# A change to a kernel

A Trainium2 kernel in raw Bass. Each change is traced through the code before it is run; then its result is given, and at the end why.

## The inputs

From the reference program:

~~~python
kernel_name = 'mk_gps_d2_gnn_r64_843e61'
~~~

The reference program's inputs, by name, type and shape:

~~~text
x: float32 [128, 768]
src: int32 [2048]
dst: int32 [2048]
L0_gnn_W1: float32 [768, 6144]
L0_gnn_a_src1: float32 [8, 768]
L0_gnn_a_dst1: float32 [8, 768]
L0_gnn_b1: float32 [6144]
L0_gnn_W2: float32 [6144, 768]
L0_gnn_a_src2: float32 [1, 768]
L0_gnn_a_dst2: float32 [1, 768]
L0_gnn_b2: float32 [768]
L0_mix_Wqkv: float32 [2304, 768]
L0_mix_Wp: float32 [768, 768]
L0_mix_bp: float32 [768]
L0_mix_w_q: float32 [12, 64]
L0_mix_w_k: float32 [12, 64]
L0_ffn_w_router: float32 [8, 768]
L0_ffn_expert_bias: float32 [8]
L0_ffn_Wg: float32 [8, 1536, 768]
L0_ffn_Wu: float32 [8, 1536, 768]
L0_ffn_Wd: float32 [8, 768, 1536]
L0_ffn_sg: float32 [1536, 768]
L0_ffn_su: float32 [1536, 768]
L0_ffn_sd: float32 [768, 1536]
L1_gnn_W1: float32 [768, 256]
L1_gnn_a_src1: float32 [4, 64]
L1_gnn_a_dst1: float32 [4, 64]
L1_gnn_b1: float32 [256]
L1_gnn_W2: float32 [256, 256]
L1_gnn_a_src2: float32 [1, 256]
L1_gnn_a_dst2: float32 [1, 256]
L1_gnn_b2: float32 [256]
L1_gnn_Wm1: float32 [256, 256]
L1_gnn_bm1: float32 [256]
L1_gnn_Wm2: float32 [256, 768]
L1_gnn_bm2: float32 [768]
L1_mix_w_qkv: float32 [768, 2304]
L1_mix_w_proj: float32 [768, 768]
L1_mix_b_proj: float32 [768]
L1_ffn_P: float32 [8, 768, 16]
L1_ffn_C: float32 [8, 64, 16]
L1_ffn_W1: float32 [8, 64, 16, 32]
L1_ffn_b1: float32 [8, 64, 32]
L1_ffn_W2: float32 [8, 64, 32, 16]
L1_ffn_b2: float32 [8, 64, 16]
L1_ffn_G1: float32 [128, 256]
L1_ffn_g1b: float32 [256]
L1_ffn_G2: float32 [256, 768]
L1_ffn_g2b: float32 [768]
~~~

## The kernel

This version passes the check below. Parts that the changes do not touch are left out, as marked.

~~~python
from contextlib import ExitStack
import concourse.bass as bass
from concourse import mybir
P = 128
N = 128
D = 768
KD = D // P
HALF = D // 2
SLOT = 3072
R = 6
S = 3
H0 = 8
# ... lines 13 to 26 left out
AX = mybir.AxisListType.X
# ... lines 28 to 38 left out
UNITS = 32
# ... lines 40 to 66 left out
def build(nc, x_d, src_d, dst_d, stream_d, small_d, wqb_d, wk_d, rows_d, ga_d, brow_d, wsm_d, w13_d, out_d):
    with ExitStack() as ctx:
        def sb(name, shape, dt=F32):
            return ctx.enter_context(nc.sbuf_tensor(name, shape, dt))
        def sem(name):
            return ctx.enter_context(nc.semaphore(name))
        ps = ctx.enter_context(nc.psum_tensor("ps", [P, 8, 512], F32))
# ... lines 74 to 82 left out
        ident = sb("ident", [P, P])
# ... lines 84 to 96 left out
        gz = sb("gz", [P, 1536])
# ... lines 98 to 114 left out
        edg = stat[:, 96:128]
        awt = sb("awt", [12, P])
        wkb = gz[:, 384:384 + D]
        zt1, ATs, dg = gz[:, 0:P], gz[:, P:2 * P], gz[:, 2 * P:3 * P]
        hsf = hsb[:].rearrange("p a n -> p (a n)")
        by_t = lambda t: t.bitcast(BF16).rearrange("p (t n) -> p t n", t=8)
        soh = [by_t(hsf[:, 0:512]), by_t(hsf[:, 512:1024])]
        doh = [by_t(hsf[:, 1024:1536]), by_t(yb[:, 0:512])]
        asb = [hsf[:, 0:FB], hsf[:, FB:2 * FB]]
        hhb = [gz[:, 0:FB], gz[:, FB:2 * FB]]
        L1Z, L1D, L1AT = gz[:, 0:512], gz[:, 512:1024], gz[:, 1024:1536]
        gT, gT2 = yb[:, 0:256], yb[:, 256:512]
        fT = yb[:, 512:768]
        xTf = hTs
        a_rows = ((hTs[:], gqm[:]), (pa[:, 0:D], wkb))
        oT5 = qkv[:, D:D + P]
        xT5 = gz[:, 1152:1152 + P]
        yT, k2 = hsb[:, 0, :], hsb[:, 1, :]
        wsm = qkv[:, 0:1024]
        zz, zTs = hsb[:, 1, 0:512], gqm[:, 256:384]
        scs, se, ww = ps[:, 4, :], gz[:, 512:1024], gz[:, 1024:1536]
        def part_of(c, a, n):
            return raw[:, c % R, a:a + n]
        PW, B2, CST = part_of(L1 + 6, FP, D), part_of(L1 + 6, FB2, P), part_of(L1 + 6, FCST, 1)
        CB, G1 = part_of(L1 + 7, FCC, 512), part_of(L1 + 7, FG1, 512)
        W2 = [part_of(L1 + 8, FW2[0], 1024), part_of(L1 + 11, FW2[1], 1024)]
        G2 = part_of(L1 + 11, FG2, 2 * D)
        w1 = [part_of(L1 + 6, 0, 2048), part_of(L1 + 7, 0, 2048), part_of(L1 + 8, 0, 2048), qkv[:, 0:2048]]
        hg = raw[:, (L1 + 9) % R:(L1 + 9) % R + 2, :].rearrange("p s c -> p (s c)")
        wcat, taken = part_of(L1 + 7, 0, 1024), part_of(L1 + 7, 1024, 512)
        whf = whi[:].rearrange("p s c -> p (s c)")
        w_ab = [whf[:, 2048 * p:2048 * (p + 1)] for p in range(4)]
        z_ab = whf[:, 8192:9216]
        wlf = wlo[:].rearrange("p s c -> p (s c)")
        expand, wTs = wlf[:, 0:2048], wlf[:, 2048:3072]
        tail_h, tail_l = (t[:].rearrange("p b n -> p (b n)")[:, 0:FB] for t in (xTh, xTl))
        wTf = eb[:, 0:512]
        sent_to = [part_of(L1 + 8, 512 * i, 512) for i in range(PLACES)]
# ... lines 153 to 158 stand in the diff
        used = sem("used")
        x_in = [sem("x_in_first"), sem("x_in_second")]
        first_in = {c: sem(f"first_in{c}") for c in HALVED}
        pieces_in = [sem("pieces_in0"), sem("pieces_in1")]
        xf_pro_ready = [sem("xf_pro_first"), sem("xf_pro_second")]
        xT5_ready = sem("xT5_ready")
        first_hi = sem("first_hi")
        first_lo = sem("first_lo")
        xf0_ready = sem("xf0_ready")
        cnt_ready = sem("cnt_ready")
        g_out = sem("g_out")
        al_ready = sem("al_ready")
        ffn_out = sem("ffn_out")
        tail_copied = sem("tail_copied")
        tail_ready = sem("tail_ready")
        edges_in = sem("edges_in")
        small_in = sem("small_in")
        wq_in = sem("wq_in")
        wk_in = sem("wk_in")
        brow_in = sem("brow_in")
        row_in = [sem("row_in_even"), sem("row_in_odd")]
        row_free = sem("row_free")
        ga_in = sem("ga_in")
        out_in = sem("out_in")
        pool_chain = sem("pool_chain")
        consts = sem("consts")
        dve_chain = sem("dve_chain")
        onehots = sem("onehots")
        count_out = sem("count_out")
        ln_var = sem("ln_var")
        ln_rstd = sem("ln_rstd")
        xn_ready = sem("xn_ready")
        xT_out = sem("xT_out")
        xTh_ready = sem("xTh_ready")
        xTl_ready = sem("xTl_ready")
        qkv_copied = sem("qkv_copied")
        mix_pe = sem("mix_pe")
        mix_dve = sem("mix_dve")
# ... lines 197 to 231 left out
        hTh_ready = sem("hTh_ready")
        hTl_ready = sem("hTl_ready")
        bias_out = sem("bias_out")
        bias_added = sem("bias_added")
        xf_ready = [sem("xf_first"), sem("xf_second")]
        gh_out = sem("gh_out")
        gh_copied = sem("gh_copied")
        wsm_in = sem("wsm_in")
        w13_in = sem("w13_in")
        block_out = sem("block_out")
        spread4_out = sem("spread4_out")
        AT4_out = sem("AT4_out")
        AT4_copied = sem("AT4_copied")
        agg4_out = sem("agg4_out")
        relu_ready = sem("relu_ready")
        g4_out = sem("g4_out")
        mlp_out = sem("mlp_out")
        squares = sem("squares")
        q_copied = sem("q_copied")
        q_squared = sem("q_squared")
        k_squared = sem("k_squared")
        norms_ready = sem("norms_ready")
        wy_ready = sem("wy_ready")
        y4_ready = sem("y4_ready")
        w1_rounded = sem("w1_rounded")
        w_ab_ready = sem("w_ab_ready")
        z_cleared = sem("z_cleared")
        fold_ready = sem("fold_ready")
        expand_ready = sem("expand_ready")
        zT_out = sem("zT_out")
        zT_copied = sem("zT_copied")
        z_out = sem("z_out")
        zh_ready = sem("zh_ready")
        zz_ready = sem("zz_ready")
        zz_out = sem("zz_out")
        z_ab_ready = sem("z_ab_ready")
        scores_out = sem("scores_out")
        top_ready = sem("top_ready")
        se_ready = sem("se_ready")
# ... lines 271 to 276 stand in the diff
        f_out = sem("f_out")
        f_gelu = sem("f_gelu")
        hid_out = sem("hid_out")
        gelu_done = sem("gelu_done")
        Y_out = sem("Y_out")
        spread_out = sem("spread_out")
        wTf_out = sem("wTf_out")
        wTf_copied = sem("wTf_copied")
        sent_in = [sem(f"sent_in{i}") for i in range(PLACES)]
        weighted = sem("weighted")
        def onehot_of(a):
            return (iota[:].unsqueeze(1).broadcast_to([P, 8, P]), edg[:, a:a + 8].unsqueeze(2).broadcast_to([P, 8, P]))
        def wait(eng, s, v):
            if not (isinstance(v, int) and v <= 0):
                eng.wait_ge(s, v)
        class Chain:
            def __init__(self, eng, s):
                self.eng, self.s, self.base, self.k = eng, s, 0, 0
            def link(self, ins):
                self.k += 1
                ins.then_inc(self.s, 1)
                self.eng.wait_ge(self.s, self.base + self.k)
        block = ctx.enter_context(nc.Block())
        @block.sync
        def _(sp):
            def load(c, k, land_extra=0):
                n = chunk_len(k)
                sp.dma_start(raw[:, k % R, 0:n], stream_d[c, :, 0:n] if isinstance(c, int)
                             else stream_d[bass.ds(c, 1), :, 0:n].rearrange("a p n -> (a p) n")).then_inc(landed[k % R], 16)
            def load_halves(c):
                a = SLOT // 2
                sp.dma_start(raw[:, c % R, 0:a], stream_d[c, :, 0:a]).then_inc(first_in[c], 16)
                sp.dma_start(raw[:, c % R, a:SLOT], stream_d[c, :, a:SLOT]).then_inc(landed[c % R], 16)
            for half in range(2):
                sp.dma_start(xres[:, half * HALF:(half + 1) * HALF], x_d[:, half * HALF:(half + 1) * HALF]).then_inc(x_in[half], 16)
            for i in range(3):
                sp.dma_start(raw[:, 0, i * PIECE:(i + 1) * PIECE], stream_d[0, :, i * PIECE:(i + 1) * PIECE]).then_inc(
                    pieces_in[i] if i < 2 else landed[0], 16)
                if i == 0:
# ... lines 316 to 387 left out
            for i, u in enumerate(SENT):
# ... lines 389 to 392 left out
                sp.dma_start(sent_to[i % PLACES], rows.unsqueeze(1).broadcast_to([4, 32, 512])).then_inc(sent_in[i % PLACES], 16)
# ... lines 394 to 398 left out
        def _(pool):
            ch = Chain(pool, pool_chain)
            ch.link(nc.gpsimd.memset(ident[:], 0.0))
            nc.gpsimd.affine_select(out=ident[:], in_=ident[:], compare_op=ALU.not_equal, fill=1.0, base=0,
# ... lines 403 to 423 left out
        def _(act):
# ... lines 425 to 432 left out
            def copy(out, in_, s):
                nc.scalar.activation(out, in_, ACT.Copy).then_inc(s, 1)
            def xT_hi(n):
                for half in range(2):
                    act.wait_ge(xT_out, 2 * n - 1 + half)
                    copy(xTh[:, 3 * half:3 * half + 3, :].rearrange("p b n -> p (b n)"), ps[:, 2 + half, 0:HALF], xTh_ready)
            def xT_first(n):
                act.wait_ge(xT_out, 2 * n - 1)
                copy(xTf[:, 0:HALF], ps[:, 2, 0:HALF], xf_ready[0])
            def x_copy(n, b0):
                for half in range(2):
                    act.wait_ge(stats_read, 2 * n - 3 + half)
                    copy(xres[:, half * HALF:(half + 1) * HALF], ps[:, b0 + half, 0:HALF], x_copied)
            def qkv_copy(i, bank):
                act.wait_ge(used, i + 1)
                n = 512 if i < 4 else 256
                copy(qkv[:, 512 * i:512 * i + n], ps[:, bank, 0:n], qkv_copied)
            def mix_softmax(n):
                act.wait_ge(mix_dve, n)
                nc.scalar.activation(awt[:], ps[0:12, 5, 128:256], ACT.Exp, bias=mst[0:12, 1:2], scale=0.125,
                                     accum_out=mst[0:12, 2:3]).then_inc(mix_act, 1)
            def h_copy(h, d, part, s, v):
# ... lines 455 to 457 left out
                copy(hsb[:, d, 512 * part:512 * part + n], ps[:, part, 0:n], h_copied)
            def soft_exp(n):
                act.wait_ge(score_ready, n)
                nc.scalar.activation(zt1, zt1, ACT.Exp, bias=nm[:, 0:1]).then_inc(exp_done, 1)
            def AT_copy(n):
                act.wait_ge(AT_out, n)
                copy(ATs, ps[:, 4, 128:256], AT_copied)
            def hT_copy(h):
                act.wait_ge(hT_out, h + 1)
                wait(act, al_out, h)
                copy(hTs[:, 0:512], ps[:, 7, :], hT_copied)
                copy(hTs[:, 512:768], ps[:, 4, 256:512], hT_copied)
            def elu_exp(n):
                wait(act, oTl_ready, n - 1)
                for bank in range(2):
                    act.wait_ge(agg_out if bank else agg_first, n)
                    for f, to in ((ACT.Exp, eb), (ACT.Relu, yb)):
# ... lines 475 to 489 left out
            def hi_half(c, half):
# ... lines 491 to 496 left out
                copy(whi[:, c % S, a], raw[:, c % R, a], hi_ready if half else first_hi)
# ... lines 498 to 501 left out
            copy(xTf[:, 0:HALF], ps[:, 2, 0:HALF], xf_pro_ready[0])
            for half in range(2):
                act.wait_ge(xf_pro_ready[half], 1)
                copy(xTh[:, 3 * half:3 * half + 3, :].rearrange("p b n -> p (b n)"), ps[:, 2 + half, 0:HALF], xTh_ready)
            act.wait_ge(landed[0], 16)
            copy(whi[:, 0, 2 * PIECE:SLOT], raw[:, 0, 2 * PIECE:SLOT], hi_ready)
            copy(xT5, xTf[:, 5 * P:D], xT5_ready)
# ... lines 509 to 522 left out
            copy(mixa, ps[:, 5, 256:268], mix_act)
# ... lines 524 to 531 left out
            copy(mixa, ps[:, 5, 256:268], mix_act)
# ... lines 533 to 537 left out
            copy(whi[:, 10 % S, halves2[1]], raw[:, 10 % R, halves2[1]], hi_ready)
# ... lines 539 to 561 left out
            copy(xTh[:].rearrange("p b n -> p (b n)")[:, 0:512], ps[:, 7, :], mix_act)
            copy(xTh[:].rearrange("p b n -> p (b n)")[:, 512:768], ps[:, 2, 0:256], mix_act)
# ... lines 564 to 582 left out
            copy(hsb[:, 0, 0:HALF], ps[:, 5, 0:HALF], g_copied)
            his(32)
            act.wait_ge(al_ready, 1)
            copy(hsb[:, 0, HALF:D], ps[:, 6, 0:HALF], g_copied)
# ... lines 587 to 591 left out
            copy(whi[:, 33 % S, halves2[1]], raw[:, 33 % R, halves2[1]], hi_ready)
            xT_hi(2)
            for half in range(2):
                act.wait_ge(xTl_ready, 3 + half)
                copy(xTf[:, half * HALF:(half + 1) * HALF], ps[:, 2 + half, 0:HALF], xf0_ready)
            his(34)
            act.wait_ge(rscore, 1)
            nc.scalar.activation(stat[:, 128:136], stat[:, 128:136], ACT.Exp, bias=nm[:, 0:1],
# ... lines 600 to 604 left out
            def hT_hi(j, free):
                act.wait_ge(T_out, j + 1)
                act.wait_ge(used, free)
                copy(oTh[:, 0:FB], ps[:, 4, :], hTh_ready)
# ... lines 609 to 626 left out
            copy(tail_h, ps[:, 4, :], tail_copied)
# ... lines 628 to 632 left out
            def q_square(bank, n, at, done):
                act.wait_ge(block_out, done)
                copy(yT[:, at:at + n], ps[:, bank, 0:n], q_copied)
# ... lines 636 to 639 left out
            def w1_round(p):
# ... lines 641 to 644 left out
                copy(w_ab[p], w1[p], w1_rounded)
            x_copy(3, 5)
            xT_first(3)
            act.wait_ge(gh_out, 1)
            copy(gqm[:, 0:256], ps[:, 5, 0:256], gh_copied)
            act.wait_ge(score_ready, 10)
            for h in range(4):
                nc.scalar.activation(L1Z[:, h * P:(h + 1) * P], L1Z[:, h * P:(h + 1) * P], ACT.Exp,
                                     bias=nm[:, h:h + 1]).then_inc(exp_done, 1)
            q_square(0, 512, 0, 4)
            q_square(1, 256, 512, 6)
            act.wait_ge(AT4_out, 1)
            copy(L1AT, ps[:, 6, :], AT4_copied)
            relu2(gT, 0, "gb1", agg4_out, 1)
            w1_round(0)
            act.wait_ge(g4_out, 1)
            copy(gqm[:, 256:512], ps[:, 5, 256:512], gh_copied)
            w1_round(1)
            act.wait_ge(score_ready, 11)
            nc.scalar.activation(L1Z[:, 0:P], L1Z[:, 0:P], ACT.Exp, bias=nm[:, 0:1]).then_inc(exp_done, 1)
            k_square(2, 512, 0, 10)
            act.wait_ge(AT4_out, 2)
            copy(L1AT[:, 0:P], ps[:, 6, 0:P], AT4_copied)
            k_square(3, 256, 512, 12)
            relu2(gT, 0, "gb2", agg4_out, 2)
            w1_round(2)
            relu2(gT2, 256, "bm1", mlp_out, 1)
            act.wait_ge(fold_ready, 1)
            copy(expand.rearrange("p (m h) -> p m h", h=32), fold.unsqueeze(2).broadcast_to([P, 64, 32]), expand_ready)
            w1_round(3)
            x_copy(4, 2)
            xT_first(4)
            act.wait_ge(z_out, 1)
            z3 = ps[:, 0, 0:P].rearrange("p (s r) -> p s r", r=16)
            zz4 = zz.rearrange("p (s q r) -> p s q r", s=8, q=4)
            for q in (0, 2):
                copy(zz4[:, :, q, :].bitcast(F32R), z3, zh_ready)
            act.wait_ge(zz_out, 1)
            act.wait_ge(z_cleared, 1)
            for half in range(2):
# ... lines 685 to 692 stand in the diff
                act.wait_ge(hid_out, u + 1)
# ... lines 694 to 711 stand in the diff
                                     bias=sm("fg1b")[:, b:b + 1]).then_inc(f_gelu, 1)
        @block.vector
        def _(dve):
            ch = Chain(dve, dve_chain)
            link = ch.link
            V = nc.vector
            def lo(c, k, n=None):
                n = n or split_len(k)
                dve.wait_ge(hi_ready, c + 1)
                V.tensor_tensor(wlo[:, k % S, 0:n], raw[:, k % R, 0:n], whi[:, k % S, 0:n].bitcast(F32),
                                ALU.subtract).then_inc(lo_ready, 1)
            def los(c):
                lo(c, c)
            def stats_half(half):
                return V.bn_stats(bst[:, 6 * half:6 * half + 6], xres[:, half * HALF:(half + 1) * HALF])
            def bank_stats(n, b0, s, v):
                for half in range(2):
                    dve.wait_ge(s, v + half)
                    V.bn_stats(bst[:, 6 * half:6 * half + 6], ps[:, b0 + half, 0:HALF]).then_inc(stats_read, 1)
                dve.wait_ge(stats_read, 2 * n - 2)
            def layernorm(n):
                link(V.bn_aggr(mv, bst))
                V.tensor_scalar(veps, mv[:, 1:2], EPS, None, ALU.add).then_inc(ln_var, 1)
                dve.wait_ge(ln_rstd, n)
                for half in range(2):
                    a = slice(half * HALF, (half + 1) * HALF)
                    wait(dve, x_copied, 2 * n - 3 + half if n > 1 else 0)
                    V.tensor_scalar(xn[:, a], xres[:, a], mv[:, 0:1], rstd, ALU.subtract, ALU.mult).then_inc(xn_ready, 1)
            def xT_lo(n):
                for half in range(2):
                    dve.wait_ge(xTh_ready, 2 * n - 1 + half)
                    b3 = slice(3 * half, 3 * half + 3)
                    V.tensor_tensor(xTl[:, b3, :].rearrange("p b n -> p (b n)"), ps[:, 2 + half, 0:HALF],
                                    xTh[:, b3, :].bitcast(F32).rearrange("p b n -> p (b n)"),
                                    ALU.subtract).then_inc(xTl_ready, 1)
            def xT_second(n):
                dve.wait_ge(xT_out, 2 * n)
                V.tensor_copy(xTf[:, HALF:D], ps[:, 3, 0:HALF]).then_inc(xf_ready[1], 1)
            def add_bias(n, b0):
                dve.wait_ge(bias_out, n)
                V.tensor_tensor(xres[:].rearrange("p (a n) -> p a n", a=2), ps[:, b0:b0 + 2, 0:HALF],
                                xres[:].rearrange("p (a n) -> p a n", a=2), ALU.add).then_inc(bias_added, 1)
# ... lines 754 to 758 left out
            def lo_part(c, half):
                dve.wait_ge(hi_ready, c + 1)
                a = slice(half * (SLOT // 2), (half + 1) * (SLOT // 2))
                return V.tensor_tensor(wlo[:, c % S, a], raw[:, c % R, a], whi[:, c % S, a].bitcast(F32), ALU.subtract)
            def lo_half(c, half):
# ... lines 764 to 768 left out
                V.tensor_tensor(wlo[:, c % S, a], raw[:, c % R, a], whi[:, c % S, a].bitcast(F32),
                                ALU.subtract).then_inc(lo_ready if half else first_lo, 1)
# ... lines 771 to 785 left out
            V.tensor_tensor(wlo[:, 0, 2 * PIECE:SLOT], raw[:, 0, 2 * PIECE:SLOT], whi[:, 0, 2 * PIECE:SLOT].bitcast(F32),
                            ALU.subtract).then_inc(lo_ready, 1)
# ... lines 788 to 794 left out
            def head_scores():
                V.tensor_reduce(mixa, xn[:].rearrange("p (h c) -> p h c", c=64), AX, ALU.add).then_inc(mix_dve, 1)
            halves = lambda t: t.rearrange("p (a n) -> p a n", a=2)
            def mix_max(n_pe):
                dve.wait_ge(mix_pe, n_pe)
                link(V.tensor_reduce(mst[0:12, 0:1], ps[0:12, 5, 128:256], AX, ALU.max))
                V.tensor_scalar(mst[0:12, 1:2], mst[0:12, 0:1], -0.125, None, ALU.mult).then_inc(mix_dve, 1)
            def mix_norm(n_act):
                dve.wait_ge(mix_act, n_act)
                link(V.reciprocal(mst[0:12, 3:4], mst[0:12, 2:3]))
                V.tensor_scalar(awt[:], awt[:], mst[0:12, 3:4], None, ALU.mult).then_inc(mix_dve, 1)
            by_head = lambda t: t.rearrange("p (h c) -> p h c", c=64)
            def mix_weigh(n_act, t):
                dve.wait_ge(mix_act, n_act)
                return V.tensor_tensor(by_head(xn[:]), by_head(t), mixa.unsqueeze(2).broadcast_to([P, 12, 64]), ALU.mult)
# ... lines 810 to 814 left out
            V.tensor_tensor(cnt[:], ps[:, 4, 0:P], ident[:], ALU.add).then_inc(cnt_ready, 1)
# ... lines 816 to 835 left out
            def alpha_diag(h):
# ... lines 837 to 839 left out
                V.tensor_scalar(dg, ident[:], al[:, 0:1], None, ALU.mult).then_inc(diag_ready, 1)
            def alpha_rows(h, d, landed_rows, last=False):
# ... lines 842 to 853 left out
                V.tensor_scalar(dg, ident[:], al[:, 0:1], None, ALU.mult).then_inc(diag_ready, 1)
            def scores(n, e_ap, z, ad):
                dve.wait_ge(E_out, n)
                link(V.scalar_tensor_tensor(z, e_ap, ad, cneg[:], ALU.add, ALU.add))
                link(V.scalar_tensor_tensor(z, z, 0.2, z, ALU.mult, ALU.max))
                V.tensor_reduce(nm[:, 0:1], z, AX, ALU.max, negate=True).then_inc(score_ready, 1)
            def weights(n, z):
                dve.wait_ge(exp_done, n)
                link(V.scalar_tensor_tensor(z, z, 1.0, cnt[:], ALU.mult, ALU.mult, accum_out=den[:, 0:1]))
                link(V.reciprocal(rcp[:, 0:1], den[:, 0:1]))
                V.tensor_scalar(z, z, rcp[:, 0:1], None, ALU.mult).then_inc(A_ready, 1)
            def elu(n):
                dve.wait_ge(y_ready, n)
                V.scalar_tensor_tensor(yb[:], eb[:], 1.0, yb[:], ALU.min, ALU.add).then_inc(elu_ready, 1)
            def o_lo(n, split=True):
                w = D if split else 5 * P
                dve.wait_ge(oTh_ready, n)
                V.scalar_tensor_tensor(oTl[:, 0:w], yb[:, 0:w], -1.0, oTh[:, 0:w].bitcast(F32), ALU.add,
                                       ALU.subtract).then_inc(oTl_ready, 1)
# ... lines 873 to 887 left out
            def step(h, c, d, k, rows, last=False, split=False):
# ... lines 889 to 896 left out
                else:
                    alpha_rows(h, d, rows, last=True)
                    elu(h)
                    V.tensor_tensor(xres[:], xres[:], qkv[:, 0:D], ALU.add).then_inc(x_summed, 1)
# ... lines 901 to 914 left out
            V.tensor_tensor(xTl[:].rearrange("p b n -> p (b n)")[:, 0:512], ps[:, 7, :],
                            xTh[:].rearrange("p b n -> p (b n)")[:, 0:512].bitcast(F32), ALU.subtract)
            V.tensor_tensor(xTl[:].rearrange("p b n -> p (b n)")[:, 512:768], ps[:, 2, 0:256],
                            xTh[:].rearrange("p b n -> p (b n)")[:, 512:768].bitcast(F32), ALU.subtract).then_inc(mix_dve, 1)
# ... lines 919 to 937 left out
            link(V.tensor_tensor(al[:, 0:2], al[:, 0:2], al[:, 2:4], ALU.add))
            V.tensor_scalar(dg, ident[:], al[:, 0:1], None, ALU.mult).then_inc(diag_ready, 1)
# ... lines 940 to 952 left out
            link(V.tensor_reduce(mx[:, 0:1], sc, AX, ALU.max))
# ... lines 954 to 956 left out
            def router_top():
                dve.wait_ge(rexp_done, 1)
                link(V.reciprocal(rcp[:, 0:1], den[:, 0:1]))
                link(V.tensor_scalar(sc, sc, rcp[:, 0:1], None, ALU.mult))
                link(V.tensor_tensor(sel, sc, sm("ebias"), ALU.add))
# ... lines 962 to 964 left out
            def router_weights():
                link(V.tensor_scalar(sel, iota[:, 0:8], v8[:, 0:1], None, ALU.is_equal))
                link(V.scalar_tensor_tensor(sel, iota[:, 0:8], v8[:, 1:2], sel, ALU.is_equal, ALU.add))
                link(V.tensor_tensor(sel, sel, sc, ALU.mult))
                link(V.tensor_reduce(den[:, 0:1], sel, AX, ALU.add))
                link(V.tensor_scalar(den[:, 0:1], den[:, 0:1], 1e-9, None, ALU.add))
                link(V.reciprocal(rcp[:, 0:1], den[:, 0:1]))
                link(V.tensor_scalar(comb[:, 3:27].rearrange("p (e t) -> p e t", t=3),
                                     sel.unsqueeze(2).broadcast_to([P, 8, 3]), rcp[:, 0:1], None, ALU.mult))
            def hT_lo(j):
                dve.wait_ge(hTh_ready, j + 1)
                V.tensor_tensor(oTl[:, 0:FB], ps[:, 4, :], oTh[:, 0:FB].bitcast(F32), ALU.subtract).then_inc(hTl_ready, 1)
# ... lines 977 to 1001 left out
            V.tensor_tensor(tail_l, ps[:, 4, :], tail_h.bitcast(F32), ALU.subtract).then_inc(tail_ready, 1)
# ... lines 1003 to 1007 left out
            to4 = lambda t: t.unsqueeze(2).broadcast_to([P, 4, P])
            dve.wait_ge(ga_in, 16)
            dve.wait_ge(gh_copied, 1)
            link(V.tensor_tensor(eb[:, 0:512].rearrange("p (a n) -> p a n", a=2),
                                 gqm[:, 0:256].unsqueeze(1).broadcast_to([P, 2, 256]),
                                 pa[:, 0:512].rearrange("p (a n) -> p a n", a=2), ALU.mult))
            link(V.tensor_reduce(al, eb[:, 0:512].rearrange("p (h c) -> p h c", c=64), AX, ALU.add))
            V.tensor_tensor(b4(L1D), ident[:].unsqueeze(1).broadcast_to([P, 4, P]), to4(al[:, 0:4]),
                            ALU.mult).then_inc(diag_ready, 1)
            V.tensor_tensor(fold, ident[:, 0:64], ident[:, 64:128], ALU.add).then_inc(fold_ready, 1)
            dve.wait_ge(spread4_out, 1)
            hd = lambda t, h: t[:, h * P:(h + 1) * P]
            for h in range(4):
                ins = V.scalar_tensor_tensor(hd(L1Z, h), ps[:, 6, h * P:(h + 1) * P], al[:, 4 + h:5 + h], cneg[:],
                                             ALU.add, ALU.add)
            link(ins)
            link(V.scalar_tensor_tensor(L1Z, L1Z, 0.2, L1Z, ALU.mult, ALU.max))
            V.tensor_reduce(nm, b4(L1Z), AX, ALU.max, negate=True).then_inc(score_ready, 1)
# ... lines 1026 to 1029 left out
            link(V.tensor_tensor(b4(L1Z), b4(L1Z), cnt[:].unsqueeze(1).broadcast_to([P, 4, P]), ALU.mult))
            link(V.tensor_reduce(den, b4(L1Z), AX, ALU.add))
            link(V.tensor_scalar(den, den, 1e-16, None, ALU.add))
            link(V.reciprocal(rcp, den))
            V.tensor_tensor(b4(L1Z), b4(L1Z), to4(rcp), ALU.mult).then_inc(A_ready, 1)
            def w1_split(p):
                dve.wait_ge(w1_rounded, p + 1)
                V.scalar_tensor_tensor(w_ab[p], w_ab[p].bitcast(F32), CST, w1[p], ALU.mult, ALU.add).then_inc(w_ab_ready, 1)
            dve.wait_ge(q_squared, 2)
            V.tensor_reduce(stat[:, 100:106], b6(xn[:]), AX, ALU.add).then_inc(squares, 1)
            V.tensor_reduce(sums[:, 0:6], b6(yT), AX, ALU.add)
# ... lines 1041 to 1044 left out
            V.tensor_scalar(hd(L1D, 0), ident[:], al[:, 0:1], None, ALU.mult).then_inc(diag_ready, 1)
            z = hd(L1Z, 0)
            dve.wait_ge(spread4_out, 2)
            link(V.scalar_tensor_tensor(z, ps[:, 6, 0:P], al[:, 1:2], cneg[:], ALU.add, ALU.add))
            link(V.scalar_tensor_tensor(z, z, 0.2, z, ALU.mult, ALU.max))
            V.tensor_reduce(nm[:, 0:1], z, AX, ALU.max, negate=True).then_inc(score_ready, 1)
            dve.wait_ge(exp_done, 14)
            link(V.scalar_tensor_tensor(z, z, 1.0, cnt[:], ALU.mult, ALU.mult, accum_out=den[:, 0:1]))
            link(V.tensor_scalar(den[:, 0:1], den[:, 0:1], 1e-16, None, ALU.add))
            link(V.reciprocal(rcp[:, 0:1], den[:, 0:1]))
            V.tensor_scalar(z, z, rcp[:, 0:1], None, ALU.mult).then_inc(A_ready, 1)
            dve.wait_ge(k_squared, 1)
            V.tensor_reduce(stat[:, 106:110], b4(k2[:, 0:512]), AX, ALU.add)
            V.tensor_reduce(sums[:, 6:10], b4(ps[:, 2, :]), AX, ALU.add)
            dve.wait_ge(k_squared, 2)
            V.tensor_reduce(stat[:, 110:112], b6(k2[:, 512:D]), AX, ALU.add).then_inc(squares, 1)
            link(V.tensor_reduce(sums[:, 10:12], b6(ps[:, 3, 0:256]), AX, ALU.add))
            w1_split(0)
            fct, both = stat[:, 136:142], stat[:, 142:148]
            link(V.tensor_tensor(fct, sums[:, 0:6], sums[:, 6:12], ALU.mult))
            dve.wait_ge(norms_ready, 2)
            link(V.tensor_tensor(both, rn[:, 0:6], rn[:, 6:12], ALU.mult))
            link(V.tensor_tensor(fct, fct, both, ALU.mult))
            link(V.tensor_scalar(fct, fct, float(N), None, ALU.add))
            link(V.reciprocal(fct, fct))
            link(V.tensor_tensor(both, both, rn[:, 6:12], ALU.mult))
            link(V.tensor_tensor(fct, fct, both, ALU.mult))
            for b in range(KD):
                ins = V.scalar_tensor_tensor(yT[:, b * P:(b + 1) * P], yT[:, b * P:(b + 1) * P],
                                             fct[:, b:b + 1], k2[:, b * P:(b + 1) * P], ALU.mult, ALU.mult)
            link(ins)
            V.memset(zz.rearrange("p (s q r) -> p s q r", s=8, q=4)[:, :, 3, 2:16], 0.0)
            V.memset(zz.rearrange("p (s q r) -> p s q r", s=8, q=4)[:, :, 3, 0:2], 1.0).then_inc(wy_ready, 1)
            dve.wait_ge(block_out, 16)
            V.tensor_tensor(yT[:, 0:512], ps[:, 4, :], yT[:, 0:512], ALU.mult).then_inc(y4_ready, 1)
            w1_split(1)
            w1_split(2)
            w1_split(3)
            dve.wait_ge(block_out, 18)
            V.tensor_tensor(yT[:, 512:D], ps[:, 1, 0:256], yT[:, 512:D], ALU.mult).then_inc(y4_ready, 1)
            bank_stats(4, 2, F_out, 3)
            layernorm(4)
            xT_second(4)
            add_bias(2, 6)
            dve.wait_ge(zT_out, 1)
            V.tensor_copy(zTs, ps[:, 5, 0:P]).then_inc(zT_copied, 1)
            zz4 = zz.rearrange("p (s q r) -> p s q r", s=8, q=4)
            dve.wait_ge(zh_ready, 2)
            V.tensor_tensor(zz4[:, :, 1, :], ps[:, 0, 0:P].rearrange("p (s r) -> p s r", r=16), zz4[:, :, 0, :],
                            ALU.subtract).then_inc(zz_ready, 1)
            dve.wait_ge(scores_out, 1)
            for s in range(8):
                ins = V.max(tv[:, 8 * s:8 * s + 8], scs[:, 64 * s:64 * s + 64])
# ... lines 1098 to 1105 stand in the diff
                for s in range(4 * g, 4 * g + 4):
                    ins = V.match_replace(out=taken[:, 64 * s:64 * s + 64], in_to_replace=tv[:, 8 * s:8 * s + 8],
# ... lines 1108 to 1127 stand in the diff
                    k = SENT.index(u)
                    dve.wait_ge(sent_in[k % PLACES], 16 * (k // PLACES) + 16)
                    made = sent_to[k % PLACES]
                else:
                    k = MADE.index(u)
                    dve.wait_ge(spread_out, k + 1)
# ... lines 1134 to 1141 stand in the diff
                V.tensor_tensor(xres[:, a], ps[:, 2 + half, 0:HALF], xres[:, a], ALU.add).then_inc(x_ready, 1)
        @block.tensor
        def _(pe):
            mm = nc.tensor.matmul
            def ready(c):
                pe.wait_ge(lo_ready, c + 1)
            def part3(out, sh, sl, wh, wl, first, last, shared=False):
                mm(out, sh, wh, start=first, stop=False, skip_group_check=shared)
                mm(out, sh, wl, start=False, stop=False, skip_group_check=shared)
                return mm(out, sl, wh, start=False, stop=last, skip_group_check=shared)
            def up(out, k, n, xh, xl, between=None):
                for t in range(KD):
                    if between and t == KD - 1:
                        between()
                    if k in NATIVE and t == KD - 1:
                        return mm(out, xT5, raw[:, k % R, t * n:(t + 1) * n], start=False, stop=True)
                    ins = part3(out, xh[:, t, :], xl[:, t, :], whi[:, k % S, t * n:(t + 1) * n],
                                wlo[:, k % S, t * n:(t + 1) * n], t == 0, t == KD - 1)
                return ins
            def down(banks, k, off, ts, sh, sl, first=False, last=False):
                for i, t in enumerate(ts):
                    for half in range(2):
                        a = off + i * D + half * HALF
                        ins = part3(ps[:, banks[half], 0:HALF], sh[:, t * P:(t + 1) * P], sl[:, t * P:(t + 1) * P],
                                    whi[:, k % S, a:a + HALF], wlo[:, k % S, a:a + HALF],
                                    first and i == 0, last and i == len(ts) - 1)
                return ins
            def transpose6(src, n):
                for half in range(2):
                    pe.wait_ge(xn_ready, 2 * n - 1 + half)
                    for b in range(3 * half, 3 * half + 3):
                        ins = nc.tensor.transpose(ps[:, 2 + half, (b % 3) * P:(b % 3 + 1) * P], src[:, b * P:(b + 1) * P], ident[:])
                    ins.then_inc(xT_out, 1)
            def first_up():
                out = ps[:, 0, :]
                at = lambda t: slice(512 * t, 512 * t + 512)
                for t in range(4):
                    if t % 2 == 0:
# ... lines 1180 to 1247 left out
            def to_rows(v):
                pe.wait_ge(mix_dve, v)
                nc.tensor.transpose(ps[0:12, 5, 128:256], mixa, ident[:]).then_inc(mix_pe, 1)
            def to_columns(v):
                pe.wait_ge(mix_dve, v)
                nc.tensor.transpose(ps[:, 5, 256:268], awt[:], ident[0:12, 0:12]).then_inc(mix_pe, 1)
# ... lines 1254 to 1261 left out
            def A_transpose(n):
                pe.wait_ge(A_ready, n)
                nc.tensor.transpose(ps[:, 4, P:2 * P], zt1, ident[:]).then_inc(AT_out, 1)
            def h_transpose(h, d):
                pe.wait_ge(h_copied, 2 * h + 2)
                wait(pe, hT_copied, 2 * h)
                for b in range(4):
                    nc.tensor.transpose(ps[:, 7, b * P:(b + 1) * P], hsb[:, d, b * P:(b + 1) * P], ident[:])
                wait(pe, AT_copied, h)
                for b in range(4, 6):
                    ins = nc.tensor.transpose(ps[:, 4, (b - 2) * P:(b - 1) * P], hsb[:, d, b * P:(b + 1) * P], ident[:])
# ... lines 1273 to 1288 left out
            def add_x(banks, half, first=False):
                mm(ps[:, banks[half], 0:HALF], ident[:], xres[:, half * HALF:(half + 1) * HALF], start=first, stop=False)
# ... lines 1291 to 1347 left out
            for b in range(6):
                out = ps[:, 7, b * P:(b + 1) * P] if b < 4 else ps[:, 2, (b - 4) * P:(b - 3) * P]
                ins = nc.tensor.transpose(out, qkv[:, 2 * D + b * P:2 * D + (b + 1) * P], ident[:])
# ... lines 1351 to 1407 left out
            def T(j, d):
                pe.wait_ge(hh_ready, j + 1)
                wait(pe, hTl_ready, j)
                for b in range(4):
                    ins = nc.tensor.transpose(ps[:, 4, b * P:(b + 1) * P], hhb[d][:, b * P:(b + 1) * P], ident[:])
# ... lines 1413 to 1480 left out
            for h in range(4):
                ins = nc.tensor.transpose(ps[:, 6, h * P:(h + 1) * P], L1Z[:, h * P:(h + 1) * P], ident[:])
# ... lines 1483 to 1502 left out
            nc.tensor.transpose(ps[:, 6, 0:P], L1Z[:, 0:P], ident[:]).then_inc(AT4_out, 1)
# ... lines 1504 to 1552 left out
                ins = mm(ps[:, 5, 0:P], PW[:, t * P:(t + 1) * P], xTf[:, t * P:(t + 1) * P], start=t == 0, stop=t == KD - 1)
            ins.then_inc(zT_out, 1)
            for t in range(KD):
                ins = mm(ps[:, 0, 0:P], xTf[:, t * P:(t + 1) * P], PW[:, t * P:(t + 1) * P], start=t == 0, stop=t == KD - 1)
            ins.then_inc(z_out, 1)
            pe.wait_ge(zT_copied, 1)
            mm(ps[:, 4, :], zTs, CB, start=True, stop=True).then_inc(scores_out, 1)
            pe.wait_ge(zz_ready, 1)
            for p in range(4):
                ins = nc.tensor.transpose(ps[:, 1, p * P:(p + 1) * P], zz[:, p * P:(p + 1) * P], ident[:])
            ins.then_inc(zz_out, 1)
            unit = lambda u: (2 * (u // 4) + u % 2, u % 4 // 2)
            def hidden(u):
                b, g = unit(u)
                for i in range(2):
                    p = 2 * g + i
                    ins = mm(ps[:, u % 4, 256 * i:256 * i + 256], w_ab[p][:, b * P:(b + 1) * P], z_ab[:, 256 * p:256 * p + 256],
                             start=True, stop=True)
                ins.then_inc(hid_out, 1)
            def spread_weights(u):
                k = MADE.index(u)
                if k >= 3:
                    pe.wait_ge(weighted, MADE[k - 3] + 1)
                b, g = unit(u)
                mm(ps[:, SPREAD[k % 3], :], expand[:, b * P:(b + 1) * P], wTs[:, 512 * g:512 * g + 512],
                   start=True, stop=True).then_inc(spread_out, 1)
            def project(u, last=False):
                b, g = unit(u)
                for s4 in range(4):
                    at = (16 * s4 + b) * 16
                    ins = mm(ps[32 * s4:32 * s4 + 16, 6, g * P:(g + 1) * P], W2[g][:, at:at + 16],
                             hg[:, 512 * (u % HELD) + s4 * P:512 * (u % HELD) + (s4 + 1) * P], start=False, stop=last,
                             skip_group_check=True)
                ins.then_inc(Y_out, 1)
            pe.wait_ge(z_ab_ready, 2)
            pe.wait_ge(w_ab_ready, 4)
            for u in range(4):
                hidden(u)
            pe.wait_ge(bias_added, 2)
            mm(ps[:, 6, 0:256], brow[96:97, 0:P], brow[96:97, 0:256], start=True, stop=False, skip_group_check=True)
            keep_busy(8, 7)
            for g in range(2):
                for u in (4 + 2 * g, 5 + 2 * g):
                    pe.wait_ge(gelu_done, u - 3)
                    hidden(u)
                pe.wait_ge(wcat_ready, 1 + g)
                for s in range(4):
                    at = 512 * g + s * P
                    ins = nc.tensor.transpose(ps[:, (5, 7)[g], s * P:(s + 1) * P], wcat[:, at:at + P], ident[:])
                ins.then_inc(wT_out, 1)
            pe.wait_ge(expand_ready, 1)
            pe.wait_ge(wT_copied[0], 1)
            spread_weights(0)
            for g in range(2):
                for s in range(4):
                    at = 256 * g + 64 * s
                    ins = mm(ps[64 * g:64 * g + 64, 4, s * P:(s + 1) * P], ww[:, at:at + 64], ident[:], start=True, stop=True)
            ins.then_inc(wTf_out, 1)
            pe.wait_ge(wT_copied[1], 1)
            spread_weights(1)
            there(L1 + 11)
            for s in range(8):
                mm(ps[32 * (s % 4):32 * (s % 4) + 16, 6, (s // 4) * P:(s // 4 + 1) * P], B2[:, 16 * s:16 * s + 16],
                   wTs[:, s * P:(s + 1) * P].bitcast(F32), start=False, stop=False, skip_group_check=True)
            pe.wait_ge(wTf_copied, 1)
            spread_weights(2)
            for u in range(0, UNITS, 2):
                pe.wait_ge(weighted, u + 2)
                for v in (u + 3, u + 4):
                    if v in MADE:
# ... lines 1623 to 1628 stand in the diff
                    hidden(u + AHEAD + 1)
            pe.wait_ge(c_copied, 1)
            for b in range(2):
                for g in range(2):
                    ins = mm(ps[:, 1 - b, 0:P], G1[:, 256 * g + b * P:256 * g + (b + 1) * P],
                             cT[:, g * P:(g + 1) * P], start=g == 0, stop=g == 1)
                ins.then_inc(f_out, 1)
            for t in range(2):
                pe.wait_ge(f_gelu, t + 1)
                for half in range(2):
                    ins = mm(ps[:, 2 + half, 0:HALF], fT[:, t * P:(t + 1) * P],
                             G2[:, D * t + half * HALF:D * t + (half + 1) * HALF], start=t == 0, stop=t == 1)
                    if t == 1:
                        ins.then_inc(F_out, 1)
def kernel(**inputs):
    import concourse.bacc as bacc
    import numpy as np
    from concourse.bass_utils import run_bass_kernel_spmd
    a = {k: np.asarray(v) for k, v in inputs.items()}
    def up(w, c0, n):
        return w[:, c0:c0 + n].reshape(KD, P, n).transpose(1, 0, 2).reshape(P, KD * n)
    def down(w, k0, n):
        return w[k0 * P:(k0 + n) * P].reshape(n, P, D).transpose(1, 0, 2).reshape(P, n * D)
    stream = np.zeros((NCH, P, SLOT), np.float32)
    def put(c, *parts):
        at = 0
        for p in parts:
            stream[c, :, at:at + p.shape[1]] = p
            at += p.shape[1]
        assert at == chunk_len(c)
    def put_qkv(cs, w):
        for i, c in enumerate(cs):
            put(c, up(w, 512 * i, 512 if i < 4 else 256))
    w1, w2 = a["L0_gnn_W1"], a["L0_gnn_W2"]
    put_qkv(range(5), a["L0_mix_Wqkv"].T)
    for h in range(2):
        put(5 + 2 * h, up(w1, D * h, 512))
        put(6 + 2 * h, up(w1, D * h + 512, 256))
# ... lines 1667 to 1691 left out
    small = np.concatenate([
# ... lines 1693 to 1695 left out
        np.broadcast_to(a["L0_ffn_expert_bias"], (P, 8)),
        part(a["L1_gnn_b1"], 2), part(a["L1_gnn_b2"], 2), part(a["L1_gnn_bm1"], 2), part(a["L1_ffn_g1b"], 2)], 1)
    rows = lambda v, n=P: np.broadcast_to(v.reshape(1, -1), (n, v.size))
# ... lines 1699 to 1708 left out
    ww = np.zeros((4, 2, 4, 16, 2048), np.float32)
    for s in range(8):
        cc[s, :, s] = a["L1_ffn_C"][s].T
        bb[:, :, s] = a["L1_ffn_b2"][s]
        ww[s // 2, s % 2, 0:3] = a["L1_ffn_W1"][s].transpose(1, 0, 2).reshape(16, 2048)
        ww[s // 2, s % 2, 3, 0:2] = a["L1_ffn_b1"][s].reshape(2048)
    ww = ww.reshape(4, P, 2048)
# ... lines 1716 to 1719 left out
    put(L1 + 6, ww[0], pz, bb.reshape(P, P), cst.reshape(P, 1))
    put(L1 + 7, ww[1], cc.reshape(P, 512), g1.reshape(P, 512))
    put(L1 + 8, ww[2], w2x[0])
# ... lines 1723 to 1725 left out
    arrays = {
        "x_in_d": a["x"], "src_d": a["src"].reshape(P, 16), "dst_d": a["dst"].reshape(P, 16), "stream_d": stream,
        "small_d": small, "wqb_d": rows(a["L0_mix_w_q"]), "wk_d": rows(a["L0_mix_w_k"]), "rows_d": a_rows, "ga_d": ga,
        "brow_d": brow, "wsm_d": wsm, "w13_d": ww[3],
# ... lines 1730 to 1736 left out
~~~

## The check

Each version is built for the chip and then run in the instruction-level simulator with its race detector on. The run must end, and the outputs must be finite and agree with the reference within bounds. A version can fail by a data race, a semaphore race, a deadlock, NaN or inf, wrong values, a read of memory that it has not written, or a refusal by the build. The simulator fills memory that was never written with NaN and refuses most reads of bytes that still belong to an earlier tile.

## Change 1, to the kernel above

~~~diff
--- before.py
+++ after.py
@@ -153,6 +153,7 @@
         cT, fold = eb[:, 0:256], eb[:, 512:576]
         tv, tden = gqm[:, 0:64], gqm[:, 64:72]
         t4 = gqm[:, 128:160]
+        rden, rdenT = gz[:, 0:256], gz[:, 256:512]
         landed = [sem(f"landed{i}") for i in range(R)]
         hi_ready = sem("hi_ready")
         lo_ready = sem("lo_ready")
@@ -271,6 +272,9 @@
         top_exp = sem("top_exp")
         se_exp = sem("se_exp")
         wcat_ready = sem("wcat_ready")
+        rden_ready = sem("rden_ready")
+        rdenT_out = sem("rdenT_out")
+        rdenT_copied = sem("rdenT_copied")
         wT_out = sem("wT_out")
         wT_copied = [sem("wT_first"), sem("wT_second")]
         c_copied = sem("c_copied")
@@ -685,8 +689,6 @@
                 r = slice(64 * half, 64 * half + 64)
                 copy(z_ab[r, :].rearrange("p (a j n) -> p a j n", a=4, j=2)[:, :, half, :],
                      ps[r, 1, :].rearrange("p (a n) -> p a n", a=4), z_ab_ready)
-            act.wait_ge(top_ready, 1)
-            nc.scalar.activation(t4, t4, ACT.Exp).then_inc(top_exp, 1)
             act.wait_ge(se_ready, 1)
             nc.scalar.activation(se, se, ACT.Exp).then_inc(se_exp, 1)
             def gelu(u, d):
@@ -694,18 +696,19 @@
                 wait(act, Y_out, u - HELD + 1)
                 at = 512 * (u % HELD)
                 nc.scalar.activation(hg[:, at:at + 512], ps[:, d, :], ACT.Gelu_apprx_tanh).then_inc(gelu_done, 1)
-            for d in range(3):
-                gelu(d, d)
+            gelu(0, 0)
             act.wait_ge(wT_out, 1)
             copy(wTs[:, 0:512], ps[:, 5, :], wT_copied[0])
+            gelu(1, 1)
+            gelu(2, 2)
+            act.wait_ge(top_ready, 1)
+            nc.scalar.activation(t4, t4, ACT.Exp).then_inc(top_exp, 1)
             for u in range(3, 6):
                 gelu(u, u % 4)
             act.wait_ge(wTf_out, 1)
             copy(wTf, ps[:, 4, :], wTf_copied)
             for u in range(6, UNITS):
                 gelu(u, u % 4)
-            act.wait_ge(Y_out, UNITS)
-            copy(cT, ps[:, 6, 0:256], c_copied)
             for b in range(2):
                 act.wait_ge(f_out, b + 1)
                 nc.scalar.activation(fT[:, b * P:(b + 1) * P], ps[:, 1 - b, 0:P], ACT.Gelu_apprx_tanh,
@@ -1098,8 +1101,6 @@
             link(ins)
             v3 = tv.rearrange("p (s k) -> p s k", k=8)
             by_s = lambda t: t.rearrange("p (s m) -> p s m", m=64)
-            V.tensor_tensor(t4.rearrange("p (s k) -> p s k", k=4), v3[:, :, 0:4], v3[:, :, 0:1].broadcast_to([P, 8, 4]),
-                            ALU.subtract).then_inc(top_ready, 1)
             V.tensor_tensor(by_s(se), by_s(scs), v3[:, :, 0:1].broadcast_to([P, 8, 64]), ALU.subtract).then_inc(se_ready, 1)
             link(V.memset(v3[:, :, 4:8], 3e38))
             for g in range(2):
@@ -1108,20 +1109,13 @@
                                           in_values=scs[:, 64 * s:64 * s + 64], imm_value=-3e38)
                 link(ins)
                 if g == 0:
-                    dve.wait_ge(top_exp, 1)
-                    link(V.tensor_reduce(tden, t4.rearrange("p (s k) -> p s k", k=4), AX, ALU.add))
-                    link(V.reciprocal(tden, tden))
                     dve.wait_ge(se_exp, 1)
                 gs = slice(256 * g, 256 * g + 256)
                 link(V.scalar_tensor_tensor(ww[:, gs], taken[:, gs], -3e38, se[:, gs], ALU.is_equal, ALU.mult))
-                link(V.tensor_tensor(by_s(ww[:, gs]), by_s(ww[:, gs]),
-                                     tden[:, 4 * g:4 * g + 4].unsqueeze(2).broadcast_to([P, 4, 64]), ALU.mult))
                 w4 = wcat[:, 512 * g:512 * g + 512].rearrange("p (s a m) -> p s a m", s=4, a=2)
                 w3 = by_s(ww[:, gs])
                 link(V.tensor_copy(w4[:, :, 0, :].bitcast(F32R), w3))
                 V.tensor_tensor(w4[:, :, 1, :], w3, w4[:, :, 0, :], ALU.subtract).then_inc(wcat_ready, 1)
-            dve.wait_ge(wT_out, 2)
-            V.tensor_copy(wTs[:, 512:1024], ps[:, 7, :]).then_inc(wT_copied[1], 1)
             def weigh_hidden(u, d):
                 dve.wait_ge(gelu_done, u + 1)
                 if u in SENT:
@@ -1134,8 +1128,21 @@
                     made = ps[:, SPREAD[k % 3], :]
                 b = hg[:, 512 * (u % HELD):512 * (u % HELD) + 512]
                 V.tensor_tensor(b, b, made, ALU.mult).then_inc(weighted, 1)
-            for u in range(UNITS):
+            V.tensor_tensor(t4.rearrange("p (s k) -> p s k", k=4), v3[:, :, 0:4], v3[:, :, 0:1].broadcast_to([P, 8, 4]),
+                            ALU.subtract).then_inc(top_ready, 1)
+            weigh_hidden(0, 0)
+            dve.wait_ge(wT_out, 2)
+            V.tensor_copy(wTs[:, 512:1024], ps[:, 7, :]).then_inc(wT_copied[1], 1)
+            for u in range(1, UNITS):
                 weigh_hidden(u, u % 4)
+                if u == 4:
+                    dve.wait_ge(top_exp, 1)
+                    link(V.tensor_reduce(tden, t4.rearrange("p (s k) -> p s k", k=4), AX, ALU.add))
+                    V.reciprocal(rden.rearrange("p (s r) -> p s r", r=32),
+                                 tden.unsqueeze(2).broadcast_to([P, 8, 32])).then_inc(rden_ready, 1)
+            dve.wait_ge(rdenT_copied, 1)
+            dve.wait_ge(Y_out, UNITS)
+            V.tensor_tensor(cT, ps[:, 6, 0:256], rdenT, ALU.mult).then_inc(c_copied, 1)
             for half in range(2):
                 dve.wait_ge(F_out, 5 + half)
                 a = slice(half * HALF, (half + 1) * HALF)
@@ -1623,6 +1630,12 @@
                         spread_weights(v)
                 for v in (u, u + 1):
                     project(v, last=v >= UNITS - 4)
+                if u == UNITS - 6:
+                    pe.wait_ge(rden_ready, 1)
+                    pe.wait_ge(gelu_done, UNITS - 3)
+                    for g in range(2):
+                        ins = mm(ps[:, 0, g * P:(g + 1) * P], rden[:, g * P:(g + 1) * P], ident[:], start=True, stop=True)
+                    ins.then_inc(rdenT_out, 1)
                 if u + AHEAD < UNITS:
                     pe.wait_ge(gelu_done, u + AHEAD - 2)
                     hidden(u + AHEAD)
~~~

### Trace

1. Hunks in order.
 - Names: `rden = gz[:, 0:256]`, `rdenT = gz[:, 256:512]`.
 - Semaphores: `rden_ready`, `rdenT_out`, `rdenT_copied`.
 - ScalarE before the gelus: the `top_ready` wait and the `t4` exponential are removed.
 - ScalarE gelu order: now gelu 0, wait `wT_out` 1, copy `wTs[:, 0:512]` from bank 5, gelu 1, gelu 2, wait `top_ready`, exp of `t4`. The closing `Y_out` wait and `cT` copy are removed.
 - VectorE: the `t4` subtract moves after the `wcat` work. The `top_exp` wait, the `tden` reduce and reciprocal, and the scaling of `ww` leave the g loop. The `wT_copied[1]` copy moves after `weigh_hidden(0, 0)`. At u == 4 `tden` and `rden` are made. The tail waits `rdenT_copied` and `Y_out`, then writes `cT`.
 - TensorE: at u == 26 two matmuls put `rden` transposed into bank 0, columns 0:256, incrementing `rdenT_out`.

2. Moved `t4` subtract. It reads `v3[:, :, 0:4]`, after `link(V.memset(v3[:, :, 4:8], 3e38))`. Does the memset spoil it? The memset writes columns 4 to 7 of each group of eight, while the subtract reads 0 to 3. `match_replace` only reads `tv`. `t4` is `gqm[:, 128:160]`, clear of `tv` (0:64), `tden` (64:72) and `zTs` (256:384). The values are intact.

3. Removed `top_exp` wait in the g loop. What else rested on it? The `se` read is covered by `dve.wait_ge(se_exp, 1)`, which stays in the g == 0 branch. `ww` is written by a linked `scalar_tensor_tensor`, then read by the linked `tensor_copy`. No ordering is lost there.

4. New ScalarE order against TensorE. ScalarE runs `gelu(0, 0)`, giving `gelu_done` = 1, then `act.wait_ge(wT_out, 1)`, and `gelu(1, 1)` only after that. TensorE issues `hidden(0)` to `hidden(3)`, then enters the g loop with g = 0:
 - u = 4: `pe.wait_ge(gelu_done, u - 3)`, so 1. Met by gelu 0. `hidden(4)` goes to bank 0.
 - u = 5: the same line asks for 2. That needs gelu 1.
 - Then `pe.wait_ge(wcat_ready, 1 + g)`, four transposes into bank 5, and `ins.then_inc(wT_out, 1)`.
 Can `wT_out` become 1 before `gelu_done` is 2? The increment sits after the u loop, on the last transpose of the same queue, and each engine's sequencer stops at its own wait. TensorE's permitted reorder pulls weight loads ahead; the Trainium skill's tensor engine page says matmuls themselves stay in program order. So TensorE holds at `gelu_done` >= 2 while ScalarE holds at `wT_out` >= 1 with gelu 1 behind it.

5. Is there another source for either semaphore? `gelu_done` is incremented in `gelu` alone among printed lines, and its uses in the kernel before the change (`u + 1`, `u - 3`, `u + AHEAD - 2`) count exactly one per gelu. `wT_out` is incremented once per g, and its other wait is `dve.wait_ge(wT_out, 2)`. An extra early increment in the left-out lines would break those counts in the passing kernel, where bank 5's copy needs the transposes finished. The former order ran gelus 0, 1 and 2 first: `gelu_done` reached 3, TensorE passed 1 and 2, and `wT_out` became 1. For g = 1, u = 6 asks 3 and u = 7 asks 4; gelu 3 followed the copy. The new order breaks exactly the ask for 2. The cycle holds on every schedule.

6. What does VectorE do meanwhile? It makes both `wcat` halves, signals `top_ready`, and reaches `weigh_hidden(0, 0)`. Whether unit 0 is in `MADE` is stated by `spread_weights(0)`, whose `MADE.index(0)` must exist; so it waits `spread_out` 1, which TensorE never reaches. Nothing on VectorE can release the cycle.

7. Could a race be reported before the stall? VectorE's two `wcat` halves are separate columns, with `wcat_ready` on the last write of each. ScalarE's gelu 0 reads bank 0 after `hid_out` 1, and TensorE's `hidden(4)` rewrites bank 0 after `gelu_done` 1. `t4` is written before `top_ready` and not touched by ScalarE before it. The new memory accesses all lie past the stall. No earlier conflict shows.

8. The tail: who increments `rdenT_copied`? VectorE does `dve.wait_ge(rdenT_copied, 1)`. The ScalarE hunk declares 19 new lines, and counting them gives 19, with no copy of bank 0 into `rdenT` and no wait on `rdenT_out`. The semaphore is new, so an untouched left-out line cannot name it. Nothing increments it, and nothing writes `rdenT`. This is a second permanent wait, independent of step 4; the unwritten read of `rdenT` lies behind it. `c_copied` would also never rise, leaving TensorE at `pe.wait_ge(c_copied, 1)`.

9. The bank 0 matmuls at u == 26: `pe.wait_ge(gelu_done, UNITS - 3)` is 29, so gelu 28, the last user of bank 0 (28 % 4 = 0), has read it. Units 29, 30 and 31 use banks 1, 2 and 3. Layout: `rden` columns 32s to 32s+31 land on partitions 32(s % 4) in half s // 4, which matches bank 6's placement of expert s. Each half is a [128, 128] fp32 matmul within one bank, which is legal. `AHEAD` and `HELD` are in left-out lines, so reaching 29 here is not established.

10. Reciprocal with a stride-0 input: `tden` broadcast to [P, 8, 32], 256 elements out to SBUF. Repeated elements in a read are fine, and the preceding reduce is linked.

11. Weighing: the first fault met is the cycle of step 4, TensorE on `gelu_done` 2 and ScalarE on `wT_out` 1, certain on any schedule. Behind it stands the wait on `rdenT_copied`, which has no increment. Both point to a kernel that should never finish.

Verdict before the run: it deadlocks (chance of passing: 2 in 100).

### Result

The version deadlocked.

~~~text
DeadlockException: Deadlock detected!
simulate(): machine quiescent with 47 timeline(s) still parked — deadlock:
  core 0 I-1779: parked on SemWait { wait: SyncWait { sync_type: semaphore, id: 244, ant_name: Some("spread_out"), wait_mode: sem_ge_imm, wait_value: Some(1), wait_reg: None }, receive_overhead_ns: 7 }
  core 0 I-317: parked on SemWait { wait: SyncWait { sync_type: semaphore, id: 246, ant_name: Some("wTf_copied"), wait_mode: sem_ge_imm, wait_value: Some(1), wait_reg: None }, receive_overhead_ns: 0 }
  core 0 I-3352: parked on SemWait { wait: SyncWait { sync_type: semaphore, id: 242, ant_name: Some("gelu_done"), wait_mode: sem_ge_imm, wait_value: Some(2), wait_reg: None }, receive_overhead_ns: 29 }
[cut]
~~~

## Trying a fix

Step 4 found it: I-3352, parked on `gelu_done` 2, is TensorE at `hidden(5)`; `spread_out` 1 (I-1779) and `wTf_copied` 1 (I-317) follow. The message is cut. Moving only `gelu(1, 1)` forward keeps the early copy. Step 8's missing `rdenT` copy is supplied too.

~~~diff
--- before.py
+++ after.py
@@ -698,7 +698,7 @@
                 nc.scalar.activation(hg[:, at:at + 512], ps[:, d, :], ACT.Gelu_apprx_tanh).then_inc(gelu_done, 1)
             gelu(0, 0)
+            gelu(1, 1)
             act.wait_ge(wT_out, 1)
             copy(wTs[:, 0:512], ps[:, 5, :], wT_copied[0])
-            gelu(1, 1)
             gelu(2, 2)
             act.wait_ge(top_ready, 1)
@@ -710,4 +710,6 @@
             for u in range(6, UNITS):
                 gelu(u, u % 4)
+            act.wait_ge(rdenT_out, 1)
+            copy(rdenT, ps[:, 0, 0:256], rdenT_copied)
             for b in range(2):
                 act.wait_ge(f_out, b + 1)
~~~

Two gelus now precede the `wT_out` wait, so TensorE can issue `hidden(5)` and the transposes. The copy fills `rdenT` and raises `rdenT_copied`; bank 0 is rewritten only after `c_copied`, which VectorE raises after that wait. Likely risks are a left-out user of `gz[:, 0:512]`, `AHEAD` placing a hidden write after `u == 26`, or a nonzero bank 6 seed that is now scaled. Each looks less likely than a pass. Chance of passing: 86 in 100.

The patched version passed the check.

The run confirms that the two hunks together end the kernel with correct values; the patched version was not run on a chip, and neither hunk was tested alone. The patch cures both faults. It gives up part of the change: the `wTs` copy follows two gelus instead of one. Moving `hidden(5)` behind the g = 0 `wT_out` increment on TensorE is another place to mend. The forecast's risks from `gz` users and `AHEAD` were guesses at left-out lines.

## Why change 1 failed

Each engine stops at its own wait, so two waits whose increments lie behind each other never end. This rule comes from the code. Before the change, gelus 0 to 2 preceded the `wT_out` wait. The second fault falls under the same reading: a wait on a semaphore that no line increments never ends. Before the change the tail had no such wait, since ScalarE wrote `cT` itself. The Trainium skill's page on debugging hangs lists unsatisfiable semaphore waits as a cause of hangs, so a chip would hang too (not run).

The trace in hindsight. The forecast before the run of the change was right, and step 4 decided it. Step 6's reading of VectorE also fits the message. Step 5 partly reasons about left-out lines, and the deadlock settles that no hidden increment frees the cycle. Step 8's second fault lay behind the first and was not reached in the failing run; the patched version supplies the wait on `rdenT_out` and the copy, and no run shows what happens without them once the cycle is gone. Step 8 is wrong to call the read of `rdenT` unwritten: its bytes, `gz[:, 256:512]`, were written earlier as part of `L1Z`, so a read without the new copy would find old values, not memory that was never written. Step 9 left open whether `gelu_done` reaches 29 at u == 26; the patched version keeps that wait and ends, which settles it in the simulator.

To carry over. When a wait is moved earlier in one engine's stream, list the increments it now precedes, and check that the awaited increment needs none of them, directly or through another engine. For each new semaphore with a wait, find the lines that raise it to the awaited count.
